# A change to a kernel

A Trainium2 kernel in raw Bass. Each change is traced through the code before it is run; then its result is given, and at the end why.

## The inputs

From the reference program:

~~~python
kernel_name = 'mk_adj_preln_d2_adj_r2_321b0d'
_drawn_inputs = setup_inputs
def setup_inputs(seed: int=0):
    np.random.seed(seed)
    _w = jnp.asarray
    def _rec_inputs():
        import jax
        import jax.numpy as jnp
        _gk = jax.random.key(seed)
        x = -0.0002928 + 1 * jax.random.normal(jax.random.fold_in(_gk, 1), (8, 1024, 128), jnp.float32)
        _a = jax.random.bernoulli(jax.random.fold_in(_gk, 2), 0.015625, (8, 1024, 1024))
        adj = _a.astype(jnp.int32)
        return (x, adj)
    x, adj = _rec_inputs()
    def _L0_gnn_setup():
        import jax, jax.numpy as jnp
        import numpy as np
        IN_F = 128
        OUT_F = 128
        ALPHA = 0.2
        def _xavier(key, shape, gain=1.414):
            fan_in, fan_out = (shape[0], shape[1])
            limit = gain * np.sqrt(6.0 / (fan_in + fan_out))
            return jax.random.uniform(key, shape, jnp.float32, -limit, limit)
        key = jax.random.key(seed)
        k1, k2, k3, k4 = jax.random.split(key, 4)
        B, N = (8, 1024)
        h = jax.random.normal(k1, (B, N, IN_F), jnp.float32)
        adj = jax.random.randint(k2, (B, N, N), 0, 2, jnp.int32)
        W = _xavier(k3, (IN_F, OUT_F))
        a = _xavier(k4, (2 * OUT_F, 1))
        return {'h': h, 'adj': adj, 'W': W, 'a': a}
    _L0_gnn_all = _L0_gnn_setup()
    _L0_gnn_in = {k: v for k, v in _L0_gnn_all.items() if k in ('W', 'a')}
    del _L0_gnn_all
    def _L1_gnn_setup():
        import jax, jax.numpy as jnp
        import numpy as np
        NEG_INF = -1000000000.0
        LEAKY_SLOPE = 0.2
        key = jax.random.key(seed)
        k1, k2, k3, k4 = jax.random.split(key, 4)
        B, N, D_in, D_out = (8, 1024, 128, 128)
        x = jax.random.normal(k1, (B, N, D_in), dtype=jnp.float32)
        adj_matrix = jax.random.randint(k2, (B, N, N), 0, 2, dtype=jnp.int32)
        W = jax.random.normal(k3, (D_out, D_in), dtype=jnp.float32) / np.sqrt(D_in)
        a = jax.random.normal(k4, (1, 2 * D_out), dtype=jnp.float32) / np.sqrt(2 * D_out)
        return {'x': x, 'adj_matrix': adj_matrix, 'W': W, 'a': a}
    _L1_gnn_all = _L1_gnn_setup()
    _L1_gnn_in = {k: v for k, v in _L1_gnn_all.items() if k in ('W', 'a')}
    del _L1_gnn_all
    return {'x': x, 'adj': adj, 'L0_gnn_W': _L0_gnn_in['W'], 'L0_gnn_a': _L0_gnn_in['a'], 'L1_gnn_W': _L1_gnn_in['W'], 'L1_gnn_a': _L1_gnn_in['a']}
def setup_inputs(seed=0):
    import zlib
    import numpy as np
    out = dict(_drawn_inputs(seed))
    spreads = {}
    factors = {}
    for name, (base, spread) in spreads.items():
        noise = np.random.default_rng([zlib.crc32(name.encode()), seed]).standard_normal(out[name].shape)
        drawn = base * np.exp(spread * noise) if base else spread * noise
        out[name] = jnp.asarray(drawn.astype(out[name].dtype))
    for name, factor in factors.items():
        out[name] = (out[name] * factor).astype(out[name].dtype)
    return out
~~~

## The kernel

This version passes the check below. Parts that the changes do not touch are left out, as marked.

~~~python
from contextlib import ExitStack
import concourse.bass as bass
from concourse import mybir
P = 128
F32 = mybir.dt.float32
I32 = mybir.dt.int32
ALU = mybir.AluOpType
ACT = mybir.ActivationFunctionType
AX_X = mybir.AxisListType.X
SLOPE = 0.2
EPS = 1e-5
EMPTY = 2.0 ** -112
Q_SCALE = 2.0 ** 80
def gat_two_layers(nc, x, adj, w0, w0t, a0, w1, w1t, a1, r_rows, out):
    B, T, _, N = adj.shape
    D = x.shape[2]
    C = D + 1
    E = D + 2
    BANK = 512
    NB = 3
    HALF = T // 2
    ADJ_SLOTS = 3
    LAST = 2 * B - 1
    LAST_SPLIT = T // 2
    WARM = (20, 2, 2, 3)
    EARLY_STATS = 6
    bank_of = [(i // NB, i % NB) for i in range(T)]
    tiles_in = [NB, NB, T - 2 * NB]
    stages = [(l, b) for l in range(2) for b in range(B)]
    stage_of = {lb: n for n, lb in enumerate(stages)}
    SPREAD = (1,)
# ... lines 32 to 34 left out
    with ExitStack() as ctx:
        def sb(name, shape, dt=F32):
            return ctx.enter_context(nc.sbuf_tensor(name, shape, dt))
        def ps(name, shape):
            return ctx.enter_context(nc.psum_tensor(name, shape, F32))
        def sem(name):
            return ctx.enter_context(nc.semaphore(name))
        ident = sb("ident", [P, P])
        neg_half = sb("neg_half", [P, T])
        gate = sb("gate", [P, 1])
        rT = sb("rT", [T, P])
        act_gate = sb("act_gate", [P, 1])
        w_ext = sb("w_ext", [P, 2, E])
        w_tr = sb("w_tr", [P, 2, D])
# ... lines 49 to 51 left out
        stats = sb("stats", [P, T, 6])
        mean2 = sb("mean2", [P, T])
        mdiff = sb("mdiff", [P, T])
        m2sum = sb("m2sum", [P, T])
        negmean = sb("negmean", [P, T])
        shift = sb("shift", [P, T])
        between = sb("between", [P, T])
        vareps = sb("vareps", [P, T])
# ... lines 60 to 70 left out
        args = sb("args", [P, 3, T])
        sqr = sb("sqr", [P, 2, 3, T])
        row_r = sb("row_r", [P, 2, N])
        uniform = sb("uniform", [P, 2, C])
        pbuf = sb("pbuf", [P, T, N])
        accs = sb("accs", [P, T, C])
        rec = sb("rec", [P, T])
# ... lines 78 to 81 left out
        tp = ps("tp", [P, 2 * BANK])
        HSUM0 = acc[:, NB - 1, 0:1]
        WA = (prj[:, 0, 0:2], acc[:, 1, 0:2])
        USUM = prj[:, NB - 1, tiles_in[-1] * E:tiles_in[-1] * E + D]
# ... lines 86 to 88 left out
        adj_in = [[sem(f"adj_in{s}_{t}") for t in range(T)] for s in range(ADJ_SLOTS)]
# ... lines 90 to 96 left out
        pool_halves = sem("pool_halves")
        pool_means = sem("pool_means")
# ... lines 99 to 103 left out
        hsum_ready = sem("hsum_ready")
        usum_done = sem("usum_done")
        q_rstd_ready = sem("q_rstd_ready")
        p_half = sem("p_half")
        sqr0_ready = sem("sqr0_ready")
        row0_ready = sem("row0_ready")
        r_spread = sem("r_spread")
# ... lines 111 to 113 left out
        bn_done = sem("bn_done")
        halves_done = sem("halves_done")
        mean_ready = sem("mean_ready")
        vareps_ready = sem("vareps_ready")
        rstd_ready = sem("rstd_ready")
        shift_ready = sem("shift_ready")
        xn_ready = sem("xn_ready")
        tr_done = sem("tr_done")
# ... lines 122 to 127 left out
        cmax_ready = sem("cmax_ready")
        z_ready = sem("z_ready")
        args_ready = sem("args_ready")
        sqr_ready = sem("sqr_ready")
        q_ready = sem("q_ready")
        r_turned = sem("r_turned")
        rT_ready = sem("rT_ready")
        r_written = sem("r_written")
        row_in = sem("row_in")
        p_ready = sem("p_ready")
# ... lines 138 to 151 left out
        def x3_at(b):
            return x_at(b).rearrange("p (t d) -> p t d", t=T)
        def adj_at(n, t):
            s = ((n % ADJ_SLOTS) * T + t) * N
            return adj_sb[:, s:s + N]
        def before_drain(n):
            return 4 if n == 1 else 2
        def spread_rows(m):
            return len([k for k in SPREAD if k < m])
        def loaded_rows(m):
            return len([k for k in range(1, m + 1) if k not in SPREAD])
        def xn_before(m):
            return T * m - HALF
        block = ctx.enter_context(nc.Block())
        @block.sync
        def _(sp):
            def load_x(b):
                sp.dma_start(x_at(b), xv[b]).then_inc(x_in[b], 16)
            def load_adj(n, t):
                if n >= ADJ_SLOTS:
                    sp.wait_ge(p_ready, T * (n - ADJ_SLOTS) + t + 1)
                sp.dma_start(adj_at(n, t), adj[stages[n][1], t]).then_inc(adj_in[n % ADJ_SLOTS][t], 16)
            def load_row(m):
                k = loaded_rows(m)
                sp.wait_ge(rT_ready, k)
                sp.dma_start(r_rows, rT[:, :]).then_inc(r_written, 16)
                sp.wait_ge(r_written, 16 * k)
                sp.dma_start(row_r[:, m % 2, :],
                             r_rows.rearrange("t p -> (t p)").partition_broadcast(P)
                             ).then_inc(row_in, 16)
            def store(b):
                sp.wait_ge(hp_free, stage_of[1, b] + 1)
                sp.dma_start(ov[b], x_at(b)).then_inc(out_stored[b], 16)
            sp.dma_start(x_sb[:, 0:HALF * D], xv[0][:, 0:HALF * D]).then_inc(x_half, 16)
            sp.dma_start(w_tr[:, 0, :], w0t).then_inc(w_in[0], 16)
            sp.dma_start(a_cols[:, 0, :], a0).then_inc(w_in[0], 16)
            sp.dma_start(w_ext[:, 0, 0:D], w0).then_inc(w_in[0], 16)
            load_x(1)
            for t in range(HALF):
                load_adj(0, t)
            load_x(2)
            for t in range(HALF, T):
                load_adj(0, t)
            for t in range(T):
                load_adj(1, t)
            load_x(3)
            for t in range(T):
                load_adj(2, t)
            for n in range(1, LAST):
                loads = n + 2 <= LAST
                if loads:
                    for t in range(3):
                        load_adj(n + 2, t)
                load_row(n + 1)
                if n + 3 < B:
                    load_x(n + 3)
                if loads:
                    for t in range(3, T):
                        load_adj(n + 2, t)
                if stages[n - 1][0] == 1:
                    store(stages[n - 1][1])
            store(B - 2)
            for k, (lo, hi) in enumerate(last_parts):
                sp.wait_ge(last_ready, k + 1)
                sp.dma_start(ov[B - 1][:, lo * D:hi * D],
                             x_at(B - 1)[:, lo * D:hi * D]).then_inc(out_stored[B - 1], 16)
            for b in range(B):
                sp.wait_ge(out_stored[b], 16 * (len(last_parts) if b == B - 1 else 1))
        @block.gpsimd
        def _(pool):
            def normaliser(m):
                pool.wait_ge(vareps_ready, m + 1)
                if m > 1:
                    pool.wait_ge(xn_ready, xn_before(m))
                nc.gpsimd.tensor_tensor(rstd[:, :], vareps[:, :], neg_half[:, :],
                                        ALU.pow).then_inc(rstd_ready, 1)
                pool.wait_ge(rstd_ready, m)
                nc.gpsimd.tensor_tensor(shift[:, :], negmean[:, :], rstd[:, :],
                                        ALU.mult).then_inc(shift_ready, 1)
            def variance(m):
                pool.wait_ge(bn_done, m + 1)
                nc.gpsimd.tensor_tensor(mdiff[:, :], stats[:, :, 1], stats[:, :, 4],
                                        ALU.subtract).then_inc(pool_halves, 1)
                nc.gpsimd.tensor_tensor(m2sum[:, :], stats[:, :, 2], stats[:, :, 5],
                                        ALU.add).then_inc(pool_halves, 1)
                pool.wait_ge(pool_halves, 3 * m + 2)
                nc.gpsimd.tensor_tensor(between[:, :], mdiff[:, :], mdiff[:, :],
                                        ALU.mult).then_inc(pool_means, 1)
                nc.gpsimd.tensor_scalar(m2sum[:, :], m2sum[:, :], D * EPS, 1.0 / D, ALU.add,
                                        ALU.mult).then_inc(pool_means, 1)
                pool.wait_ge(pool_means, 4 * m + 2)
                nc.gpsimd.tensor_scalar(between[:, :], between[:, :], 0.25, None,
                                        ALU.mult).then_inc(pool_means, 1)
                pool.wait_ge(pool_means, 4 * m + 3)
                nc.gpsimd.tensor_tensor(vareps[:, :], m2sum[:, :], between[:, :],
                                        ALU.add).then_inc(vareps_ready, 1)
            def centre(m):
                nc.gpsimd.tensor_tensor(mean2[:, :], stats[:, :, 1], stats[:, :, 4],
                                        ALU.add).then_inc(pool_halves, 1)
                pool.wait_ge(pool_halves, 3 * m)
                nc.gpsimd.tensor_scalar(negmean[:, :], mean2[:, :], -0.5, None,
                                        ALU.mult).then_inc(pool_means, 1)
            nc.gpsimd.memset(ident[:, :], 0.0).then_inc(const_set, 1)
            pool.wait_ge(const_set, 1)
            nc.gpsimd.affine_select(out=ident[:, :], in_=ident[:, :],
                                    compare_op=ALU.not_equal, fill=1.0, base=0,
                                    pattern=[[-1, P]], channel_multiplier=1).then_inc(const_set, 1)
            nc.gpsimd.memset(neg_half[:, :], -0.5).then_inc(const_set, 1)
            nc.gpsimd.memset(uniform[:, :, D:C], EMPTY * N).then_inc(const_set, 1)
            pool.wait_ge(const_set, 4)
            variance(0)
            pool.wait_ge(vareps_ready, 1)
            nc.gpsimd.tensor_tensor(rstd0[:, :], vareps[:, :], neg_half[:, :],
                                    ALU.pow).then_inc(rstd0_ready, 1)
            pool.wait_ge(rstd0_ready, 1)
            pool.wait_ge(xn_ready, HALF)
            pool.wait_ge(xn_dve, HALF)
            pool.wait_ge(bn_done, 2)
            centre(1)
            variance(1)
            for m in range(1, LAST + 1):
                normaliser(m)
        @block.scalar
        def _(act):
            def centre_first():
# ... lines 277 to 285 left out
            def copy_hsum_first():
                act.wait_ge(hsum_done, 1)
                nc.scalar.activation(hsum[:, :], HSUM0, ACT.Copy).then_inc(hsum_ready, 1)
            def copy_row_first():
                act.wait_ge(r_spread, 2)
                nc.scalar.activation(row_r[:, 0, N // 2:N], tp[:, N // 2:N],
                                     ACT.Copy).then_inc(row0_ready, 1)
                act.wait_ge(p_half, 1)
                nc.scalar.activation(row_r[:, 0, 0:N // 2], tp[:, 0:N // 2],
                                     ACT.Copy).then_inc(row0_ready, 1)
            def scale_wh_first(tiles):
                act.wait_ge(q_rstd_ready, 1)
                if tiles[-1] >= 2 * NB:
                    act.wait_ge(e_copied, 3)
                for t in tiles:
                    k, s = bank_of[t]
                    nc.scalar.activation(wh[:, 0, t, 0:D], prj[:, k, s * E:s * E + D], ACT.Copy,
                                         scale=q_rstd[:, t:t + 1]).then_inc(wh_ready, 1)
            def normalise(m):
                act.wait_ge(tr_done, m)
                act.wait_ge(shift_ready, m)
                nc.scalar.activation(act_gate[:, :], shift[:, 0:1], ACT.Copy)
                src = x3_at(stages[m][1])
                for t in range(T):
                    nc.scalar.activation(xn[:, t, :], src[:, t, :], ACT.Identity,
                                         bias=shift[:, t:t + 1],
                                         scale=rstd[:, t:t + 1]).then_inc(xn_ready, 1)
            def copy_hT(m):
                act.wait_ge(tr_done, m + 1)
                nc.scalar.activation(hT[:, :], tp[:, :], ACT.Relu,
                                     accum_out=hsum[:, :]).then_inc(hT_ready, 1)
            def exps(m):
                act.wait_ge(args_ready, m + 1)
                nc.scalar.activation(sqr[:, m % 2, :, :], args[:, :, :],
                                     ACT.Exp).then_inc(sqr_ready, 1)
                act.wait_ge(sqr_ready, m + 1)
                nc.scalar.mul(wh[:, m % 2, :, D], sqr[:, m % 2, 1, :], Q_SCALE).then_inc(q_ready, 1)
            def scale_wh(m, tiles=range(T)):
                act.wait_ge(q_ready, m + 1)
                for t in tiles:
                    k, s = bank_of[t]
                    nc.scalar.activation(wh[:, m % 2, t, 0:D], prj[:, k, s * E:s * E + D],
                                         ACT.Copy,
                                         scale=wh[:, m % 2, t, D:C]).then_inc(wh_ready, 1)
# ... lines 330 to 342 left out
                    cols = slice(h * (N // 2), (h + 1) * (N // 2))
                    nc.scalar.activation(row_r[:, m % 2, cols], tp[:, cols],
                                         ACT.Copy).then_inc(row_copied, 1)
            def copy_r(m):
                act.wait_ge(r_turned, loaded_rows(m))
                nc.scalar.activation(rT[:, :], tp[0:T, 0:P], ACT.Copy).then_inc(rT_ready, 1)
            def scale_accs(e):
                act.wait_ge(rec_ready, e + 1)
                for t in range(T):
                    op = nc.scalar.activation(hp[:, t, :], hp[:, t, :], ACT.Copy,
                                              scale=rec[:, t:t + 1])
                op.then_inc(hp_ready, 1)
            def elu_exp(e):
                l, b = stages[e]
                act.wait_ge(hp_ready, e + 1)
                if b > 0:
                    act.wait_ge(x1_ready, b)
                nc.scalar.activation(ex[:, :, :], hp, ACT.Exp).then_inc(ex_ready, 1)
                act.wait_ge(ex_ready, b + 1)
                nc.scalar.activation(ex[:, :, :], ex[:, :, :], ACT.Relu, bias=1.0,
                                     scale=-1.0).then_inc(elu_ready, 1)
# ... lines 364 to 376 left out
            exps_first()
            copy_hsum_first()
            scale_wh_first(range(1))
            copy_row_first()
            scale_wh_first(range(1, 3))
            normalise(1)
            scale_wh_first(range(3, T - 1))
            copy_hT(1)
            scale_wh_first(range(T - 1, T))
            normalise(2)
            exps(1)
            scale_wh(1, range(3))
            copy_row(1)
            scale_wh(1, range(3, T))
            copy_hT(2)
            for n in range(1, LAST + 1):
                elu = stages[n - 1][0] == 0
                if n == LAST:
                    seed_last()
                scale_accs(n - 1)
                if n < LAST:
                    exps(n + 1)
                    copy_r(n + 1)
                    elu_exp(n - 1) if elu else None
                    if n + 2 <= LAST:
                        normalise(n + 2)
                    scale_wh(n + 1)
                if n + 2 <= LAST:
                    copy_hT(n + 2)
        @block.vector
        def _(dve):
# ... lines 408 to 446 left out
            def statistics(m):
                l, b = stages[m]
                if l:
                    dve.wait_ge(x1_ready, b + 1)
                else:
                    dve.wait_ge(x_in[b], 16)
                dve.wait_ge(vareps_ready, m)
                nc.vector.memset(gate[:, :], 0.0)
                src = x3_at(b)
                for t in range(T):
                    st = nc.vector.bn_stats(stats[:, t, :], src[:, t, :])
                st.then_inc(bn_done, 1)
            def moments(m):
                dve.wait_ge(bn_done, m + 1)
                dve.wait_ge(shift_ready, m - 1)
                nc.vector.tensor_tensor(mdiff[:, :], stats[:, :, 1], stats[:, :, 4],
                                        ALU.subtract).then_inc(halves_done, 1)
                nc.vector.scalar_tensor_tensor(m2sum[:, :], stats[:, :, 2], D * EPS, stats[:, :, 5],
                                               ALU.add, ALU.add).then_inc(halves_done, 1)
                nc.vector.tensor_tensor(mean2[:, :], stats[:, :, 1], stats[:, :, 4],
                                        ALU.add).then_inc(halves_done, 1)
                dve.wait_ge(halves_done, 3 * m - 3)
                nc.vector.scalar_tensor_tensor(between[:, :], mdiff[:, :], 0.25, mdiff[:, :],
                                               ALU.mult, ALU.mult).then_inc(mean_ready, 1)
                nc.vector.tensor_scalar(negmean[:, :], mean2[:, :], -0.5, None,
                                        ALU.mult).then_inc(mean_ready, 1)
                dve.wait_ge(mean_ready, 2 * m - 2)
                nc.vector.scalar_tensor_tensor(vareps[:, :], m2sum[:, :], 1.0 / D, between[:, :],
                                               ALU.mult, ALU.add).then_inc(vareps_ready, 1)
            def copy_e_first():
# ... lines 477 to 492 left out
            def copy_e(m):
                dve.wait_ge(prj_done, m + 1)
                full = prj[:, 0:2, 0:NB * E].rearrange("p b (s e) -> p b s e", e=E)[:, :, :, D:E]
                nc.vector.tensor_copy(ecol[:, 0:2 * NB, :].rearrange("p (b s) e -> p b s e", b=2),
                                      full).then_inc(e_copied, 1)
                part = prj[:, 2, 0:tiles_in[2] * E].rearrange("p (s e) -> p s e", e=E)[:, :, D:E]
                nc.vector.tensor_copy(ecol[:, 2 * NB:T, :], part).then_inc(e_copied, 1)
                nc.vector.tensor_scalar(uniform[:, m % 2, 0:D], USUM, EMPTY, None,
                                        ALU.mult).then_inc(e_copied, 1)
                dve.wait_ge(e_copied, 3 * m + 3)
                nc.vector.tensor_reduce(emax[:, :], ecol[:, :, 1], AX_X, ALU.max).then_inc(emax_ready, 1)
# ... lines 504 to 516 left out
            def exp_args(m):
                dve.wait_ge(emax_spread, m + 1)
                nc.vector.tensor_reduce(cmax[:, :], tp[:, 0:P], AX_X, ALU.max).then_inc(cmax_ready, 1)
                dve.wait_ge(cmax_ready, m + 1)
                nc.vector.tensor_scalar(zrow[:, :], ecol[:, :, 0], cmax[:, 0:1], 0.0, ALU.add,
                                        ALU.max).then_inc(z_ready, 1)
                nc.vector.tensor_scalar(args[:, 0, :], ecol[:, :, 1], cmax[:, 0:1], 1.0 - SLOPE,
                                        ALU.subtract, ALU.mult)
                nc.vector.tensor_scalar(args[:, 1, :], ecol[:, :, 1], cmax[:, 0:1], SLOPE,
                                        ALU.subtract, ALU.mult)
                dve.wait_ge(z_ready, m + 1)
                nc.vector.tensor_scalar(args[:, 2, :], zrow[:, :], SLOPE - 1.0, None,
                                        ALU.mult).then_inc(args_ready, 1)
            def mask_half(cols, row):
                return nc.vector.scalar_tensor_tensor(pbuf[:, 0, cols], row, sqr[:, 0, 0, 0:1],
                                                      adj_at(0, 0)[:, cols], ALU.max, ALU.min)
            def masks_first():
                lo, hi = slice(0, N // 2), slice(N // 2, N)
                dve.wait_ge(adj_in[0][0], 16)
                dve.wait_ge(r_spread, 1)
                mask_half(lo, tp[:, lo]).then_inc(p_half, 1)
                dve.wait_ge(row0_ready, 1)
                mask_half(hi, row_r[:, 0, hi]).then_inc(p_ready, 1)
            def masks(n, tiles):
                for t in tiles:
                    dve.wait_ge(adj_in[n % ADJ_SLOTS][t], 16 * (n // ADJ_SLOTS + 1))
                    if n == 0:
                        dve.wait_ge(row0_ready, 2)
                    elif t == 0:
                        dve.wait_ge(p_used, n)
                        if n in SPREAD:
                            dve.wait_ge(row_copied, 2 * spread_rows(n) + 2)
                        else:
                            dve.wait_ge(row_in, 16 * loaded_rows(n))
                    nc.vector.scalar_tensor_tensor(pbuf[:, t, :], row_r[:, n % 2, :],
                                                   sqr[:, n % 2, 0, t:t + 1], adj_at(n, t),
                                                   ALU.max, ALU.min).then_inc(p_ready, 1)
# ... lines 554 to 563 left out
            def take_acc(e):
                for k in range(NB):
                    copy_acc(e, k)
                dve.wait_ge(acc_copied, NB * e + NB)
                nc.vector.reciprocal(rec[:, :], accs[:, :, D]).then_inc(rec_ready, 1)
# ... lines 569 to 578 left out
            def add_hp(b):
                e = stage_of[1, b]
                dve.wait_ge(hp_ready, e + 1)
                nc.vector.tensor_tensor(x3_at(b), hp, x3_at(b), ALU.add).then_inc(hp_free, 1)
# ... lines 583 to 616 left out
            nc.vector.tensor_tensor(q_rstd[:, :], wh[:, 0, :, D], rstd0[:, :],
                                    ALU.mult).then_inc(q_rstd_ready, 1)
            masks_first()
            uniform_first()
            masks(0, (1, 2, 3))
            statistics(2)
            moments(2)
            masks(0, (4,))
            copy_e(1)
            masks(0, (5,))
            exp_args(1)
            masks(0, (6, 7))
            for n in range(1, LAST):
                l, b = stages[n - 1]
                if n + 2 <= LAST:
                    statistics(n + 2)
                    moments(n + 2)
                k = before_drain(n)
                masks(n, range(k))
                take_acc(n - 1)
                copy_e(n + 1)
                masks(n, (k,))
                exp_args(n + 1)
                masks(n, range(k + 1, 6))
                if l == 0:
                    add_elu(b)
                    masks(n, (6,))
                    add_x(b)
                    masks(n, (7,))
                else:
                    add_hp(b)
                    masks(n, (6, 7))
            masks(LAST, range(before_drain(LAST)))
            take_acc(LAST - 1)
            masks(LAST, (2, 3, 4))
            add_hp(B - 2)
            masks(LAST, (5, 6, 7))
            last()
        @block.tensor
        def _(pe):
# ... lines 657 to 676 left out
            def transposes(m):
                if m == 1:
                    pe.wait_ge(p_ready, 1)
                    pe.wait_ge(row0_ready, 2)
                elif m - 1 in SPREAD:
                    pe.wait_ge(row_copied, 2 * spread_rows(m))
                else:
                    pe.wait_ge(rT_ready, loaded_rows(m - 1))
                pe.wait_ge(xn_ready, xn_before(m + 1))
                for t in range(T):
                    mm = turn(t)
                mm.then_inc(tr_done, 1)
# ... lines 689 to 710 left out
            def project(m):
                l = stages[m][0]
                pe.wait_ge(hT_ready, m + 1)
                pe.wait_ge(wh_ready, T * m)
                if m == 1:
                    pe.wait_ge(e_copied, 3)
                    pe.wait_ge(wext_ready[1], 1)
                for t, (k, s) in enumerate(bank_of):
                    nc.tensor.matmul(prj[:, k, s * E:(s + 1) * E], hT[:, t * P:(t + 1) * P],
                                     w_ext[:, l, :], start=(s == 0), stop=True,
                                     skip_group_check=True)
                nc.tensor.matmul(USUM, hsum[:, 0:1].to_broadcast([P, P]), w_ext[:, l, 0:D],
                                 start=False, stop=True, skip_group_check=True).then_inc(prj_done, 1)
            def spread_emax(m):
                pe.wait_ge(emax_ready, m + 1)
                nc.tensor.transpose(tp[:, 0:P], emax[:, 0:1].to_broadcast([P, P]),
                                    ident[:, :]).then_inc(emax_spread, 1)
            def spread_r_first():
                pe.wait_ge(sqr0_ready, 1)
                for t in range(T):
                    mm = nc.tensor.transpose(tp[:, t * P:(t + 1) * P],
                                             sqr[:, 0, 2, t:t + 1].to_broadcast([P, P]), ident[:, :])
                    if t % 4 == 3:
                        mm.then_inc(r_spread, 1)
            def spread_r(m):
                pe.wait_ge(sqr_ready, m + 1)
                for t in range(T):
                    mm = nc.tensor.transpose(tp[:, t * P:(t + 1) * P],
                                             sqr[:, m % 2, 2, t:t + 1].to_broadcast([P, P]),
                                             ident[:, :])
                    if t % 4 == 3:
                        mm.then_inc(row_spread, 1)
            def turn_r(m):
                pe.wait_ge(sqr_ready, m + 1)
                nc.tensor.transpose(tp[0:T, 0:P], sqr[:, m % 2, 2, :],
                                    ident[:, :]).then_inc(r_turned, 1)
            def place(n, i):
                if n < LAST:
                    return bank_of[i]
                return next((k, i - lo) for k, (lo, hi) in enumerate(last_parts) if lo <= i < hi)
# ... lines 751 to 753 left out
            def attend(n, tiles):
                for t in tiles:
                    if n == 0:
                        pe.wait_ge(wh_ready, t + 1)
                    elif t == 0:
                        pe.wait_ge(wh_ready, T * n + T)
                    halved = n == 0 and t == 0
                    if halved:
                        pe.wait_ge(p_half, 1)
                    else:
                        pe.wait_ge(p_ready, T * n + t + 1)
                    for i in range(T):
                        k, s = place(n, i)
                        if halved and i == T // 2:
                            pe.wait_ge(p_ready, 1)
                        if t == 0 and s == 0 and n > 0 and k < NB:
                            pe.wait_ge(acc_copied, NB * (n - 1) + k + 1)
                        if t == 0 and k >= NB:
                            pe.wait_ge(seeded_last, k - NB + 1)
                        mm = nc.tensor.matmul(sum_at(k, s), pbuf[:, t, i * P:(i + 1) * P],
                                              wh[:, n % 2, t, :],
                                              start=(t == 0 and s == 0 and k < NB),
                                              stop=(t == T - 1), skip_group_check=True)
                        if t == T - 1 and s == tiles_in[k] - 1:
                            mm.then_inc(acc_done, 1)
                    if n < LAST and t == before_drain(n + 1) - 1:
                        mm.then_inc(p_used, 1)
            def attend_last():
                for k, (lo, hi) in enumerate(last_parts):
# ... lines 783 to 798 left out
            keep_warm(WARM[3])
            spread_r_first()
            usum_first()
            attend(0, (0, 1))
            transposes(1)
            attend(0, (2,))
            project(1)
            attend(0, (3,))
            spread_emax(1)
            attend(0, (4,))
            spread_r(1)
            attend(0, (5, 6))
            transposes(2)
            attend(0, (7,))
            for n in range(1, LAST):
                project(n + 1)
                attend(n, (0,))
                spread_emax(n + 1)
                attend(n, (1,))
                turn_r(n + 1)
                attend(n, (2, 3, 4, 5))
                if n + 2 <= LAST:
                    transposes(n + 2)
                attend(n, (6, 7))
            attend(LAST, range(LAST_SPLIT))
            attend_last()
def kernel(x, adj, L0_gnn_W, L0_gnn_a, L1_gnn_W, L1_gnn_a):
# ... lines 826 to 840 left out
    for name, a in ins.items():
        a = np.ascontiguousarray(a)
        arrays[f"in_{name}"] = a
        aps.append(nc.dram_tensor(f"in_{name}", a.shape, mybir.dt.from_np(a.dtype),
                                  kind="ExternalInput").ap())
    r_rows = nc.dram_tensor("r_rows", (t, P), F32, kind="Internal").ap()
    res = nc.dram_tensor("out_x", x.shape, F32, kind="ExternalOutput").ap()
# ... lines 848 to 851 left out
~~~

## The check

Each version is built for the chip and then run in the instruction-level simulator with its race detector on. The run must end, and the outputs must be finite and agree with the reference within bounds. A version can fail by a data race, a semaphore race, a deadlock, NaN or inf, wrong values, a read of memory that it has not written, or a refusal by the build. The simulator fills memory that was never written with NaN and refuses most reads of bytes that still belong to an earlier tile.

## Change 1, to the kernel above

~~~diff
--- before.py
+++ after.py
@@ -24,6 +24,7 @@
     LAST_SPLIT = T // 2
     WARM = (20, 2, 2, 3)
     EARLY_STATS = 6
+    DRAIN = 2
     bank_of = [(i // NB, i % NB) for i in range(T)]
     tiles_in = [NB, NB, T - 2 * NB]
     stages = [(l, b) for l in range(2) for b in range(B)]
@@ -42,7 +43,6 @@
         ident = sb("ident", [P, P])
         neg_half = sb("neg_half", [P, T])
         gate = sb("gate", [P, 1])
-        rT = sb("rT", [T, P])
         act_gate = sb("act_gate", [P, 1])
         w_ext = sb("w_ext", [P, 2, E])
         w_tr = sb("w_tr", [P, 2, D])
@@ -71,6 +71,7 @@
         args = sb("args", [P, 3, T])
         sqr = sb("sqr", [P, 2, 3, T])
         row_r = sb("row_r", [P, 2, N])
+        row_by_node = sb("row_by_node", [P, N])
         uniform = sb("uniform", [P, 2, C])
         pbuf = sb("pbuf", [P, T, N])
         accs = sb("accs", [P, T, C])
@@ -104,7 +105,7 @@
         hsum_ready = sem("hsum_ready")
         usum_done = sem("usum_done")
         q_rstd_ready = sem("q_rstd_ready")
-        p_half = sem("p_half")
+        p_part = sem("p_part")
         sqr0_ready = sem("sqr0_ready")
         row0_ready = sem("row0_ready")
         r_spread = sem("r_spread")
@@ -130,8 +131,7 @@
         args_ready = sem("args_ready")
         sqr_ready = sem("sqr_ready")
         q_ready = sem("q_ready")
-        r_turned = sem("r_turned")
-        rT_ready = sem("rT_ready")
+        row_sorted = sem("row_sorted")
         r_written = sem("r_written")
         row_in = sem("row_in")
         p_ready = sem("p_ready")
@@ -154,8 +154,8 @@
         def adj_at(n, t):
             s = ((n % ADJ_SLOTS) * T + t) * N
             return adj_sb[:, s:s + N]
-        def before_drain(n):
-            return 4 if n == 1 else 2
+        def pool_round(m):
+            return m if m < 2 else m - 1
         def spread_rows(m):
             return len([k for k in SPREAD if k < m])
         def loaded_rows(m):
@@ -173,12 +173,14 @@
                 sp.dma_start(adj_at(n, t), adj[stages[n][1], t]).then_inc(adj_in[n % ADJ_SLOTS][t], 16)
             def load_row(m):
                 k = loaded_rows(m)
-                sp.wait_ge(rT_ready, k)
-                sp.dma_start(r_rows, rT[:, :]).then_inc(r_written, 16)
+                line = r_rows.rearrange("t p -> (t p)")
+                sp.wait_ge(sqr_ready, m + 1)
+                sp.dma_start(line.rearrange("(p t) -> p t", t=T),
+                             sqr[:, m % 2, 2, :]).then_inc(r_written, 16)
                 sp.wait_ge(r_written, 16 * k)
-                sp.dma_start(row_r[:, m % 2, :],
-                             r_rows.rearrange("t p -> (t p)").partition_broadcast(P)
-                             ).then_inc(row_in, 16)
+                if k > 1:
+                    sp.wait_ge(row_sorted, k - 1)
+                sp.dma_start(row_by_node[:, :], line.partition_broadcast(P)).then_inc(row_in, 16)
             def store(b):
                 sp.wait_ge(hp_free, stage_of[1, b] + 1)
                 sp.dma_start(ov[b], x_at(b)).then_inc(out_stored[b], 16)
@@ -192,9 +194,10 @@
             load_x(2)
             for t in range(HALF, T):
                 load_adj(0, t)
+            load_x(3)
             for t in range(T):
                 load_adj(1, t)
-            load_x(3)
+            load_x(4)
             for t in range(T):
                 load_adj(2, t)
             for n in range(1, LAST):
@@ -203,8 +206,8 @@
                     for t in range(3):
                         load_adj(n + 2, t)
                 load_row(n + 1)
-                if n + 3 < B:
-                    load_x(n + 3)
+                if n + 4 < B:
+                    load_x(n + 4)
                 if loads:
                     for t in range(3, T):
                         load_adj(n + 2, t)
@@ -219,6 +222,31 @@
                 sp.wait_ge(out_stored[b], 16 * (len(last_parts) if b == B - 1 else 1))
         @block.gpsimd
         def _(pool):
+            def centre(m):
+                pool.wait_ge(bn_done, m + 1)
+                nc.gpsimd.tensor_tensor(mean2[:, :], stats[:, :, 1], stats[:, :, 4],
+                                        ALU.add).then_inc(pool_halves, 1)
+                pool.wait_ge(pool_halves, 3 * pool_round(m))
+                nc.gpsimd.tensor_scalar(negmean[:, :], mean2[:, :], -0.5, None,
+                                        ALU.mult).then_inc(pool_means, 1)
+            def variance(m):
+                k = pool_round(m)
+                pool.wait_ge(bn_done, m + 1)
+                nc.gpsimd.tensor_tensor(mdiff[:, :], stats[:, :, 1], stats[:, :, 4],
+                                        ALU.subtract).then_inc(pool_halves, 1)
+                nc.gpsimd.tensor_tensor(m2sum[:, :], stats[:, :, 2], stats[:, :, 5],
+                                        ALU.add).then_inc(pool_halves, 1)
+                pool.wait_ge(pool_halves, 3 * k + 2)
+                nc.gpsimd.tensor_tensor(between[:, :], mdiff[:, :], mdiff[:, :],
+                                        ALU.mult).then_inc(pool_means, 1)
+                nc.gpsimd.tensor_scalar(m2sum[:, :], m2sum[:, :], D * EPS, 1.0 / D, ALU.add,
+                                        ALU.mult).then_inc(pool_means, 1)
+                pool.wait_ge(pool_means, 4 * k + 2)
+                nc.gpsimd.tensor_scalar(between[:, :], between[:, :], 0.25, None,
+                                        ALU.mult).then_inc(pool_means, 1)
+                pool.wait_ge(pool_means, 4 * k + 3)
+                nc.gpsimd.tensor_tensor(vareps[:, :], m2sum[:, :], between[:, :],
+                                        ALU.add).then_inc(vareps_ready, 1)
             def normaliser(m):
                 pool.wait_ge(vareps_ready, m + 1)
                 if m > 1:
@@ -228,29 +256,6 @@
                 pool.wait_ge(rstd_ready, m)
                 nc.gpsimd.tensor_tensor(shift[:, :], negmean[:, :], rstd[:, :],
                                         ALU.mult).then_inc(shift_ready, 1)
-            def variance(m):
-                pool.wait_ge(bn_done, m + 1)
-                nc.gpsimd.tensor_tensor(mdiff[:, :], stats[:, :, 1], stats[:, :, 4],
-                                        ALU.subtract).then_inc(pool_halves, 1)
-                nc.gpsimd.tensor_tensor(m2sum[:, :], stats[:, :, 2], stats[:, :, 5],
-                                        ALU.add).then_inc(pool_halves, 1)
-                pool.wait_ge(pool_halves, 3 * m + 2)
-                nc.gpsimd.tensor_tensor(between[:, :], mdiff[:, :], mdiff[:, :],
-                                        ALU.mult).then_inc(pool_means, 1)
-                nc.gpsimd.tensor_scalar(m2sum[:, :], m2sum[:, :], D * EPS, 1.0 / D, ALU.add,
-                                        ALU.mult).then_inc(pool_means, 1)
-                pool.wait_ge(pool_means, 4 * m + 2)
-                nc.gpsimd.tensor_scalar(between[:, :], between[:, :], 0.25, None,
-                                        ALU.mult).then_inc(pool_means, 1)
-                pool.wait_ge(pool_means, 4 * m + 3)
-                nc.gpsimd.tensor_tensor(vareps[:, :], m2sum[:, :], between[:, :],
-                                        ALU.add).then_inc(vareps_ready, 1)
-            def centre(m):
-                nc.gpsimd.tensor_tensor(mean2[:, :], stats[:, :, 1], stats[:, :, 4],
-                                        ALU.add).then_inc(pool_halves, 1)
-                pool.wait_ge(pool_halves, 3 * m)
-                nc.gpsimd.tensor_scalar(negmean[:, :], mean2[:, :], -0.5, None,
-                                        ALU.mult).then_inc(pool_means, 1)
             nc.gpsimd.memset(ident[:, :], 0.0).then_inc(const_set, 1)
             pool.wait_ge(const_set, 1)
             nc.gpsimd.affine_select(out=ident[:, :], in_=ident[:, :],
@@ -266,10 +271,10 @@
             pool.wait_ge(rstd0_ready, 1)
             pool.wait_ge(xn_ready, HALF)
             pool.wait_ge(xn_dve, HALF)
-            pool.wait_ge(bn_done, 2)
-            centre(1)
-            variance(1)
             for m in range(1, LAST + 1):
+                if m != 2:
+                    centre(m)
+                    variance(m)
                 normaliser(m)
         @block.scalar
         def _(act):
@@ -287,10 +292,10 @@
                 act.wait_ge(hsum_done, 1)
                 nc.scalar.activation(hsum[:, :], HSUM0, ACT.Copy).then_inc(hsum_ready, 1)
             def copy_row_first():
-                act.wait_ge(r_spread, 2)
+                act.wait_ge(r_spread, 4)
                 nc.scalar.activation(row_r[:, 0, N // 2:N], tp[:, N // 2:N],
                                      ACT.Copy).then_inc(row0_ready, 1)
-                act.wait_ge(p_half, 1)
+                act.wait_ge(p_part, 2)
                 nc.scalar.activation(row_r[:, 0, 0:N // 2], tp[:, 0:N // 2],
                                      ACT.Copy).then_inc(row0_ready, 1)
             def scale_wh_first(tiles):
@@ -301,12 +306,13 @@
                     k, s = bank_of[t]
                     nc.scalar.activation(wh[:, 0, t, 0:D], prj[:, k, s * E:s * E + D], ACT.Copy,
                                          scale=q_rstd[:, t:t + 1]).then_inc(wh_ready, 1)
-            def normalise(m):
-                act.wait_ge(tr_done, m)
-                act.wait_ge(shift_ready, m)
-                nc.scalar.activation(act_gate[:, :], shift[:, 0:1], ACT.Copy)
+            def normalise(m, tiles=range(T)):
+                if tiles[0] == 0:
+                    act.wait_ge(tr_done, m)
+                    act.wait_ge(shift_ready, m)
+                    nc.scalar.activation(act_gate[:, :], shift[:, 0:1], ACT.Copy)
                 src = x3_at(stages[m][1])
-                for t in range(T):
+                for t in tiles:
                     nc.scalar.activation(xn[:, t, :], src[:, t, :], ACT.Identity,
                                          bias=shift[:, t:t + 1],
                                          scale=rstd[:, t:t + 1]).then_inc(xn_ready, 1)
@@ -343,9 +349,13 @@
                     cols = slice(h * (N // 2), (h + 1) * (N // 2))
                     nc.scalar.activation(row_r[:, m % 2, cols], tp[:, cols],
                                          ACT.Copy).then_inc(row_copied, 1)
-            def copy_r(m):
-                act.wait_ge(r_turned, loaded_rows(m))
-                nc.scalar.activation(rT[:, :], tp[0:T, 0:P], ACT.Copy).then_inc(rT_ready, 1)
+            def sort_row(m):
+                k = loaded_rows(m)
+                act.wait_ge(row_in, 16 * k)
+                act.wait_ge(p_ready, T * (m - 1))
+                nc.scalar.activation(row_r[:, m % 2, :].rearrange("q (t p) -> q t p", t=T),
+                                     row_by_node[:, :].rearrange("q (p t) -> q t p", t=T),
+                                     ACT.Copy).then_inc(row_sorted, 1)
             def scale_accs(e):
                 act.wait_ge(rec_ready, e + 1)
                 for t in range(T):
@@ -383,11 +393,11 @@
             scale_wh_first(range(3, T - 1))
             copy_hT(1)
             scale_wh_first(range(T - 1, T))
-            normalise(2)
+            normalise(2, range(6))
             exps(1)
-            scale_wh(1, range(3))
+            normalise(2, range(6, T))
             copy_row(1)
-            scale_wh(1, range(3, T))
+            scale_wh(1)
             copy_hT(2)
             for n in range(1, LAST + 1):
                 elu = stages[n - 1][0] == 0
@@ -396,11 +406,15 @@
                 scale_accs(n - 1)
                 if n < LAST:
                     exps(n + 1)
-                    copy_r(n + 1)
-                    elu_exp(n - 1) if elu else None
+                    if elu:
+                        elu_exp(n - 1)
                     if n + 2 <= LAST:
                         normalise(n + 2)
-                    scale_wh(n + 1)
+                    early = T // 2 if elu else T
+                    scale_wh(n + 1, range(early))
+                    sort_row(n + 1)
+                    if early < T:
+                        scale_wh(n + 1, range(early, T))
                 if n + 2 <= LAST:
                     copy_hT(n + 2)
         @block.vector
@@ -465,12 +479,12 @@
                                                ALU.add, ALU.add).then_inc(halves_done, 1)
                 nc.vector.tensor_tensor(mean2[:, :], stats[:, :, 1], stats[:, :, 4],
                                         ALU.add).then_inc(halves_done, 1)
-                dve.wait_ge(halves_done, 3 * m - 3)
+                dve.wait_ge(halves_done, 3)
                 nc.vector.scalar_tensor_tensor(between[:, :], mdiff[:, :], 0.25, mdiff[:, :],
                                                ALU.mult, ALU.mult).then_inc(mean_ready, 1)
                 nc.vector.tensor_scalar(negmean[:, :], mean2[:, :], -0.5, None,
                                         ALU.mult).then_inc(mean_ready, 1)
-                dve.wait_ge(mean_ready, 2 * m - 2)
+                dve.wait_ge(mean_ready, 2)
                 nc.vector.scalar_tensor_tensor(vareps[:, :], m2sum[:, :], 1.0 / D, between[:, :],
                                                ALU.mult, ALU.add).then_inc(vareps_ready, 1)
             def copy_e_first():
@@ -527,16 +541,15 @@
                 dve.wait_ge(z_ready, m + 1)
                 nc.vector.tensor_scalar(args[:, 2, :], zrow[:, :], SLOPE - 1.0, None,
                                         ALU.mult).then_inc(args_ready, 1)
-            def mask_half(cols, row):
-                return nc.vector.scalar_tensor_tensor(pbuf[:, 0, cols], row, sqr[:, 0, 0, 0:1],
-                                                      adj_at(0, 0)[:, cols], ALU.max, ALU.min)
             def masks_first():
-                lo, hi = slice(0, N // 2), slice(N // 2, N)
                 dve.wait_ge(adj_in[0][0], 16)
-                dve.wait_ge(r_spread, 1)
-                mask_half(lo, tp[:, lo]).then_inc(p_half, 1)
-                dve.wait_ge(row0_ready, 1)
-                mask_half(hi, row_r[:, 0, hi]).then_inc(p_ready, 1)
+                dve.wait_ge(sqr_ready, 1)
+                for q in range(4):
+                    cols = slice(q * (N // 4), (q + 1) * (N // 4))
+                    dve.wait_ge(r_spread, q + 1)
+                    nc.vector.scalar_tensor_tensor(
+                        pbuf[:, 0, cols], tp[:, cols], sqr[:, 0, 0, 0:1], adj_at(0, 0)[:, cols],
+                        ALU.max, ALU.min).then_inc(p_part if q < 3 else p_ready, 1)
             def masks(n, tiles):
                 for t in tiles:
                     dve.wait_ge(adj_in[n % ADJ_SLOTS][t], 16 * (n // ADJ_SLOTS + 1))
@@ -547,7 +560,7 @@
                         if n in SPREAD:
                             dve.wait_ge(row_copied, 2 * spread_rows(n) + 2)
                         else:
-                            dve.wait_ge(row_in, 16 * loaded_rows(n))
+                            dve.wait_ge(row_sorted, loaded_rows(n))
                     nc.vector.scalar_tensor_tensor(pbuf[:, t, :], row_r[:, n % 2, :],
                                                    sqr[:, n % 2, 0, t:t + 1], adj_at(n, t),
                                                    ALU.max, ALU.min).then_inc(p_ready, 1)
@@ -617,27 +630,25 @@
             nc.vector.tensor_tensor(q_rstd[:, :], wh[:, 0, :, D], rstd0[:, :],
                                     ALU.mult).then_inc(q_rstd_ready, 1)
             masks_first()
+            masks(0, (1,))
             uniform_first()
-            masks(0, (1, 2, 3))
+            masks(0, (2, 3))
             statistics(2)
             moments(2)
-            masks(0, (4,))
+            masks(0, (4, 5))
             copy_e(1)
-            masks(0, (5,))
+            masks(0, (6,))
             exp_args(1)
-            masks(0, (6, 7))
+            masks(0, (7,))
+            statistics(3)
             for n in range(1, LAST):
                 l, b = stages[n - 1]
-                if n + 2 <= LAST:
-                    statistics(n + 2)
-                    moments(n + 2)
-                k = before_drain(n)
-                masks(n, range(k))
+                masks(n, range(DRAIN))
                 take_acc(n - 1)
                 copy_e(n + 1)
-                masks(n, (k,))
+                masks(n, (DRAIN,))
                 exp_args(n + 1)
-                masks(n, range(k + 1, 6))
+                masks(n, range(DRAIN + 1, 6))
                 if l == 0:
                     add_elu(b)
                     masks(n, (6,))
@@ -646,9 +657,11 @@
                 else:
                     add_hp(b)
                     masks(n, (6, 7))
-            masks(LAST, range(before_drain(LAST)))
+                if n + 3 <= LAST:
+                    statistics(n + 3)
+            masks(LAST, range(DRAIN))
             take_acc(LAST - 1)
-            masks(LAST, (2, 3, 4))
+            masks(LAST, range(DRAIN, 5))
             add_hp(B - 2)
             masks(LAST, (5, 6, 7))
             last()
@@ -681,7 +694,7 @@
                 elif m - 1 in SPREAD:
                     pe.wait_ge(row_copied, 2 * spread_rows(m))
                 else:
-                    pe.wait_ge(rT_ready, loaded_rows(m - 1))
+                    pe.wait_ge(cmax_ready, m)
                 pe.wait_ge(xn_ready, xn_before(m + 1))
                 for t in range(T):
                     mm = turn(t)
@@ -730,7 +743,7 @@
                 for t in range(T):
                     mm = nc.tensor.transpose(tp[:, t * P:(t + 1) * P],
                                              sqr[:, 0, 2, t:t + 1].to_broadcast([P, P]), ident[:, :])
-                    if t % 4 == 3:
+                    if t % 2 == 1:
                         mm.then_inc(r_spread, 1)
             def spread_r(m):
                 pe.wait_ge(sqr_ready, m + 1)
@@ -740,10 +753,6 @@
                                              ident[:, :])
                     if t % 4 == 3:
                         mm.then_inc(row_spread, 1)
-            def turn_r(m):
-                pe.wait_ge(sqr_ready, m + 1)
-                nc.tensor.transpose(tp[0:T, 0:P], sqr[:, m % 2, 2, :],
-                                    ident[:, :]).then_inc(r_turned, 1)
             def place(n, i):
                 if n < LAST:
                     return bank_of[i]
@@ -757,14 +766,14 @@
                         pe.wait_ge(wh_ready, t + 1)
                     elif t == 0:
                         pe.wait_ge(wh_ready, T * n + T)
-                    halved = n == 0 and t == 0
-                    if halved:
-                        pe.wait_ge(p_half, 1)
-                    else:
+                    in_parts = n == 0 and t == 0
+                    if not in_parts:
                         pe.wait_ge(p_ready, T * n + t + 1)
                     for i in range(T):
                         k, s = place(n, i)
-                        if halved and i == T // 2:
+                        if in_parts and i in (0, 2, 4):
+                            pe.wait_ge(p_part, i // 2 + 1)
+                        if in_parts and i == 6:
                             pe.wait_ge(p_ready, 1)
                         if t == 0 and s == 0 and n > 0 and k < NB:
                             pe.wait_ge(acc_copied, NB * (n - 1) + k + 1)
@@ -776,7 +785,7 @@
                                               stop=(t == T - 1), skip_group_check=True)
                         if t == T - 1 and s == tiles_in[k] - 1:
                             mm.then_inc(acc_done, 1)
-                    if n < LAST and t == before_drain(n + 1) - 1:
+                    if n < LAST and t == DRAIN - 1:
                         mm.then_inc(p_used, 1)
             def attend_last():
                 for k, (lo, hi) in enumerate(last_parts):
@@ -799,24 +808,22 @@
             keep_warm(WARM[3])
             spread_r_first()
             usum_first()
-            attend(0, (0, 1))
+            attend(0, (0, 1, 2))
             transposes(1)
-            attend(0, (2,))
+            attend(0, (3,))
             project(1)
-            attend(0, (3,))
+            attend(0, (4,))
             spread_emax(1)
-            attend(0, (4,))
+            attend(0, (5,))
             spread_r(1)
-            attend(0, (5, 6))
+            attend(0, (6,))
             transposes(2)
             attend(0, (7,))
             for n in range(1, LAST):
                 project(n + 1)
                 attend(n, (0,))
                 spread_emax(n + 1)
-                attend(n, (1,))
-                turn_r(n + 1)
-                attend(n, (2, 3, 4, 5))
+                attend(n, (1, 2, 3, 4, 5))
                 if n + 2 <= LAST:
                     transposes(n + 2)
                 attend(n, (6, 7))
~~~

### Trace

1. Hunks in order.
 - `DRAIN = 2` replaces `before_drain`. `rT`, `r_turned`, `rT_ready`, `turn_r` and `copy_r` go. `row_by_node` [P, N] and `row_sorted` arrive, and `p_half` becomes `p_part`.
 - `load_row` stores `sqr[:, m % 2, 2, :]` to `r_rows` and broadcasts it into `row_by_node`. x loads move one stage earlier.
 - Pool: `centre` and `variance` run for every m except 2, counted by `pool_round`.
 - ACT: `copy_row_first` waits `r_spread` 4 and `p_part` 2. `normalise(2)` and `scale_wh` are split, and `sort_row` is new.
 - DVE: constants in `moments`; `masks_first` reads `tp` in quarters; `masks` waits `row_sorted`; `statistics(n + 3)` closes each trip.
 - PE: `transposes` waits `cmax_ready`; `spread_r_first` increments at `t % 2 == 1`; `attend` waits by quarter; `p_used` is at t = 1; the stage 0 order changes.

2. `p_used`. The increment follows `attend(n, 1)`. `masks(n+1, range(2))` rewrites pbuf tiles 0 and 1 only, and `take_acc(n)` stands before tile 2. Could tile 2 be rewritten early at n=1, where four tiles used to come first? The loop now has `masks(n, range(DRAIN))` and then `take_acc(n - 1)` for n=1 too. The body of `copy_acc` is left out. No new exposure.

3. Pool counts. `pool_halves`: variance(0) gives 2 (wait 2), centre(1) 3 (wait 3), variance(1) 5 (wait 5), centre(3) 6 with k=2 (wait 6), variance(3) 8 (wait 8). At m=15, k=14: centre reaches 42 and waits 42. `pool_means`: 3, then 4, 6 (wait 6), 7 (wait 7), then 8, 10 (wait 10), 11 (wait 11). The counts agree.

4. `vareps_ready` has two producers. variance(1) gives 2. moments(2) on DVE gives 3 only after `dve.wait_ge(shift_ready, m - 1)`, meaning shift(1), which follows variance(1). variance(3) waits `bn_done` 4, and statistics(3) waited `vareps_ready` 3. The increments are ordered. The same chain puts DVE's reads of mdiff, mean2 and m2sum in moments(2) before Pool's rewrites. `halves_done` 3 and `mean_ready` 2 equal the old expressions at m=2, the only call left.

5. Are the statistics reused too early? `statistics(n+3)` waits `vareps_ready` n+3, which variance(n+2) gives after its reads of `stats`. For n=12, m=15, b=7 it waits `x1_ready` 8, given by the stage 7 add_x in trip n=8. The rewrite of rstd for m waits `xn_ready` 8m-4, which is normalise(m-1) complete: 12 at m=2, 116 at m=15. Splitting normalise(2) leaves its total at 8.

6. Row path. m=2: k=1; SP waits `sqr_ready` 3, writes `r_rows`, waits `r_written` 16, then broadcasts. m=3: k=2; it waits `r_written` 32 and `row_sorted` 1. m=15: k=14, `row_sorted` 13. Address p*8+t is written from sqr partition p, column t, and `"q (p t) -> q t p"` into `"q (t p) -> q t p"` puts it at t*128+p. The values match the old order. Does the DRAM line get overwritten while the previous broadcast reads it? exps(m) is issued on ACT after sort_row(m-1), which waited `row_in` 16(k-1), so `sqr_ready` m+1 carries that. The same wait protects sqr against exps(m+2).

7. `row_r[m % 2]` was read by masks(m-2). `act.wait_ge(p_ready, T * (m - 1))` is 8 at m=2 and 112 at m=15, exactly stages 0 to m-2. masks(m, 0) then waits `row_sorted` loaded_rows(m). `row_by_node` is written by DMA before its first read, through `row_in`.

8. `tp` in the steady state. spread_emax(n+1) writes it, and exp_args(n+1) reads it and raises `cmax_ready` to n+2. transposes(n+2) waits `cmax_ready` n+2. project(n+1), ahead of spread_emax, waits `hT_ready` n+2, so the ACT read of `tp` is over. With turn_r gone nothing else is in `tp`. That reuse is ordered.

9. Deadlock in stage 0. attend tile 2 needs wh 3, given before normalise(1). transposes(1) needs `xn_ready` 12. project(1) needs hT 2 and `wh_ready` 8, both reachable after uniform_first (body left out). attend 4 needs `p_ready` 5, which needs moments(2), which needs shift 1 from Pool. spread_emax(1) leads to exp_args(1), exps(1), spread_r(1), copy_row(1), transposes(2) with `row_copied` 2 and `xn_ready` 20. Trip n: normalise(n+2) needs shift n+2 from statistics(n+2), done at the end of trip n-1, or before the loop for n=1. sort_row(n+1) needs SP load_row(n+1), itself needing exps(n+1) and older sorts. No cycle appears.

10. Stage 0 row and banks. `tp` is [P, 1024] fp32, two 2 KiB banks: columns 0-511 and 512-1023. PE writes columns 128t to 128t+127. The old `if t % 4 == 3` gave `r_spread` 1 only when the first bank was full. Now r_spread 1 comes after t=1, and `dve.wait_ge(r_spread, q + 1)` with q=0 releases DVE to read columns 0-255. PE goes straight on to t=2 and t=3, columns 256-511, in the same bank and all four quadrants. Does anything hold PE until p_part 1? The loop in `spread_r_first` has a single wait, `sqr0_ready` 1, before t=0. Nothing orders the pair. The columns are disjoint, yet the Trainium skill's PSUM page says a TensorE write and a VectorE read on one bank and quadrant collide even at disjoint columns, and that nothing arbitrates. The second bank repeats this: q=2 reads 512-767 at r_spread 3 while t=6 and t=7 write 768-1023.

11. ACT against DVE. `act.wait_ge(r_spread, 4)` releases a copy of `tp[:, N // 2:N]`, bank 1. DVE's q=2 and q=3 now read bank 1 too; the old code read `row_r[:, 0, hi]` from SBUF after `row0_ready` 1. ACT does not wait p_part 3 or p_ready 1 and DVE does not wait row0_ready, so two reads of one bank are unordered, again a collision by that page. The low half is safe: `p_part` 2 follows q=1.

12. The rest of that spot. `sqr[:, 0, 0, 0:1]` gains the wait `sqr_ready` 1. attend waits p_part 1, 2, 3 and p_ready 1 at i = 0, 2, 4, 6, matching 256-column quarters. Stage 0 still gives 8 to p_ready. transposes(1) waits p_ready 1 and row0_ready 2, after all reads. Each mask has one PSUM tensor input, which is legal.

13. Space: +4096 bytes for row_by_node, less rT; the total cannot be formed because several allocations are left out.

14. Weighing. Counts, values and progress hold through the last stage. The quarter hand-off leaves PE writing a bank that DVE reads, and ACT and DVE reading one bank, with no semaphore between them. DVE follows PE closely there, so overlap is likely. The first fault met would be the bank conflict in `spread_r_first` with `masks_first`. The remaining doubt is whether the detector counts accesses to disjoint columns. The forecast is a data race.

Verdict before the run: it fails with a data race (chance of passing: 30 in 100).

### Result

The version failed with a data race.

~~~text
PsumBankConflict: PSUM bank conflict (core 0): DVE READ(tp) and the earlier PE WRITE(tp) both use PSUM bank 6, partitions 0-31, and nothing orders them: the earlier instruction is PE instruction #56 and engine DVE is only synchronized with PE instructions through #54.
Prior Instruction I-2373 :  PE Matmult out=[dt.float32@tp_set+384:[[1024, 128], [1, 128]]] in=[dt.float32@ident_set:[[128, 128], [1, 128]], dt.float32@sqr_set+19:[[48, 128], [0, 128]]] start_tensor_calc=True stop_tensor_calc=True is_transpose=True tile_size=(128, 128) tile_position=(0, 0)  update:S[r_spread]++1
Current Instruction I-1415 : DVE TensorScalarPtr wait:S[r_spread]>=1 out=[dt.float32@pbuf_set:[[8192, 128], [1, 256]]] in=[dt.float32@tp_set:[[1024, 128], [1, 256]], dt.float32@sqr_set:[[48, 128], [1, 1]], dt.int32@adj_sb_set:[[24576, 128], [1, 256]]] op0=AluOpType.max reverse0=False op1=AluOpType.min reverse1=False apply_transpose=False is_tensor_scalar_addr=False is_scalar_tensor_tensor=True is_tensor_tensor_scan=False negate_second_output=False  update:S[p_part]++1
~~~

## Trying a fix

Step 10 found it: the DVE read is the `q = 0` mask, released by `r_spread` 1, and the PE write at `tp_set+384` is the transpose of t = 3, in the same bank 6. Step 11's ACT and DVE pair is mended too.

~~~diff
--- before.py
+++ after.py
@@ -293,9 +293,9 @@
                 nc.scalar.activation(hsum[:, :], HSUM0, ACT.Copy).then_inc(hsum_ready, 1)
             def copy_row_first():
-                act.wait_ge(r_spread, 4)
-                nc.scalar.activation(row_r[:, 0, N // 2:N], tp[:, N // 2:N],
-                                     ACT.Copy).then_inc(row0_ready, 1)
                 act.wait_ge(p_part, 2)
                 nc.scalar.activation(row_r[:, 0, 0:N // 2], tp[:, 0:N // 2],
+                                     ACT.Copy).then_inc(row0_ready, 1)
+                act.wait_ge(p_ready, 1)
+                nc.scalar.activation(row_r[:, 0, N // 2:N], tp[:, N // 2:N],
                                      ACT.Copy).then_inc(row0_ready, 1)
             def scale_wh_first(tiles):
@@ -547,5 +547,5 @@
                 for q in range(4):
                     cols = slice(q * (N // 4), (q + 1) * (N // 4))
-                    dve.wait_ge(r_spread, q + 1)
+                    dve.wait_ge(r_spread, 2 * (q // 2) + 2)
                     nc.vector.scalar_tensor_tensor(
                         pbuf[:, 0, cols], tp[:, cols], sqr[:, 0, 0, 0:1], adj_at(0, 0)[:, cols],
~~~

DVE now reads each bank of `tp` only after its four transposes, at `r_spread` 2 and 4. ACT copies the low bank after `p_part` 2 and the high one after `p_ready` 1, behind DVE's reads. The quarter hand-off to PE stays, no count changes, and `masks_first` never waits on ACT, so no cycle arises. A left-out reader of `row0_ready` 1, or a later fault hidden by this one, is the remaining risk; a pass is likely. Chance of passing: 79 in 100.

The patched version passed the check.

The pass confirms that the patched version is race-free under this check; it was not run on a chip. The patch cures both conflicts, though the ACT part was not tested alone. It gives up DVE reading half-filled banks and ACT's overlap with DVE on the upper bank. The forecast's "`masks_first` never waits on ACT" most likely does not hold: it waits `sqr_ready` 1, which ACT's left-out `exps_first` likely raises. ACT runs `exps_first` before `copy_row_first`, so that wait makes no cycle.

## Why change 1 failed

The PSUM page of the Trainium skill makes the bank and quadrant the unit of conflict, reads against reads included, and disjoint columns do not help. Before the change, `if t % 4 == 3` filled a whole bank before DVE's lower read, and the upper mask read `row_r` in SBUF. On a chip an overlap would matter: the skill measured the `PSUM_COLLISION` error, with colliding reads mostly returning wrong data. This kernel was not run there.

The trace in hindsight. Step 10 decided it. The open doubt of step 14, whether the detector counts disjoint columns, is settled: it does. Step 11's second fault follows from the code, but the failing run stopped before showing it and no run kept it alone. Steps 2 and 9 rested partly on the left-out bodies of `copy_acc` and `uniform_first`, and step 13 could form no space total; the patched version builds and passes with that space. The patch leaves the row path, Pool counts and steady-state `tp` reuse of steps 3 to 8 as they were, and its pass fits their closings.

To carry over. When a PSUM hand-off is split into finer pieces, check that no two engines touch one 2 KiB bank and quadrant unordered, reads included, whatever the columns. A step that hands over only part of a bank is sound only where the producer stays out of that bank and quadrant until the reader is done.
